# A change to a kernel

A Trainium2 kernel in raw Bass. Each change is traced through the code before it is run; then its result is given, and at the end why.

## The inputs

The reference program's inputs, by name, type and shape:

~~~text
x: float32 [100000, 16]
src: int32 [50000]
dst: int32 [50000]
edge_attr_2: float32 [50000, 2]
edge_attr_8: float32 [50000, 8]
edge_weight: float32 [50000]
node_vec1: float32 [100000, 1]
L0_gnn_weight: float32 [16]
L0_gnn_self_loop_weight: float32 []
L1_gnn_weight: float32 [4, 4, 16, 16]
L2_gnn_ln_g_n: float32 [16]
L2_gnn_ln_b_n: float32 [16]
L2_gnn_We_n: float32 [8, 128]
L2_gnn_be_n: float32 [128]
L2_gnn_Wr_n: float32 [16, 8]
L2_gnn_b_n: float32 [8]
L2_gnn_ln_g_r: float32 [16]
L2_gnn_ln_b_r: float32 [16]
L2_gnn_We_r: float32 [8, 128]
L2_gnn_be_r: float32 [128]
L2_gnn_Wr_r: float32 [16, 8]
L2_gnn_b_r: float32 [8]
L3_gnn_W_msg_tp: float32 [16, 8, 16]
L3_gnn_W_msg_lin: float32 [16, 16]
L3_gnn_W_upd_tp: float32 [16, 16, 16]
L3_gnn_W_upd_lin: float32 [16, 16]
~~~

## The kernel

This version passes the check below. Parts that the changes do not touch are left out, as marked.

~~~python
import concourse.bass as bass
from concourse import mybir
from contextlib import ExitStack
P = 128
N, E, D = 100000, 50000, 16
COLS = 784
NPAD = P * COLS
BC = 14
NB = COLS // BC
BW = BC * D
CH = 112
NCH = COLS // CH
CW = CH * D
PER = CH // BC
FULL = N // COLS
LAST = N - FULL * COLS
WIDE = FULL // 16 * 16
ET = E // P
REST = E - ET * P
EC = 392
VS, GS = 14, 28
NAT = ET + 1
T = 448
G = 8
GROUPS = T // G
RING = 4
ROUNDS = GROUPS // RING
FD, FS = 21, 13
D_EW, D_SRC, D_LO, D_HI, D_REV, D_FWD = 0, 1, 2, 3, 4, 12
S_FWD, S_UV, S_DST, S_LO, S_HI = 0, 8, 10, 11, 12
T2 = 8
A9 = T2 + 1
HALF = 8
ZW = 448
EPS = 1e-5
class Steps:
    def __init__(self, eng, sem):
        self.eng, self.sem, self.base, self.turn, self.per, self.k = eng, sem, 0, 0, 0, 0
    def begin(self, turn, per):
        self.turn, self.per, self.k = turn, per, 0
    def end(self, turns):
        assert self.k == self.per, (self.k, self.per)
        self.base += self.per * turns
        self.begin(0, 0)
    def close(self):
        self.base += self.k
        self.begin(0, 0)
    def did(self, instruction):
        self.k += 1
        instruction.then_inc(self.sem, 1)
    def settle(self):
        self.eng.wait_ge(self.sem, self.turn * self.per + (self.base + self.k))
def build_gnn(nc, x_in, src_in, dst_in, attr2_in, attr8_in, attr8_rev_in, ew_in, w0_in, slw_in, w1_in,
# ... lines 54 to 57 left out
    ALU, ACT, AX = mybir.AluOpType, mybir.ActivationFunctionType, mybir.AxisListType
    NORM_MSG = float((D * T2) ** -0.5)
    NORM_UPD = float((D * D) ** -0.5)
    NORM_LIN = float(D ** -0.5)
    ctx = ExitStack()
    with ctx:
        def sb(name, shape, dt=f32):
            return ctx.enter_context(nc.sbuf_tensor(name, shape, dt))
        def sem(name):
            return ctx.enter_context(nc.semaphore(name))
        table = nc.dram_tensor("table", (NPAD, D), f32)
        rec_by = [nc.dram_tensor("edges_by_dst", (P * T, FD), f32),
                  nc.dram_tensor("edges_by_src", (P * T, FS), f32)]
        scan = [nc.dram_tensor(f"scan{s}", (P, T * BW), f32) for s in range(2)]
# ... lines 72 to 75 left out
        work = sb("work", [P, 9216])
# ... lines 77 to 87 left out
        small = sb("small", [P, 5 * CH])
# ... lines 89 to 94 left out
        w0 = sb("w0", [P, D])
        slw1 = sb("slw1", [P, 1])
        gains = [sb(f"gain{s}", [P, 1]) for s in range(2)]
        shifts = [sb(f"shift{s}", [P, 1]) for s in range(2)]
# ... lines 99 to 103 left out
        wrraw = [sb(f"wrraw{s}", [P, D]) for s in range(2)]
        wuraw = sb("wuraw", [P, D])
        at = 0
        def stage(words, dt=f32):
            nonlocal at
            at += words
            ap = x[:, at - words:at]
            return ap.bitcast(dt) if dt != f32 else ap
        ids = [stage(EC, i32), stage(EC, i32)]
        ew_s = stage(EC)
        a2_s, a8_s, r8_s = stage(EC * 2), stage(EC * T2), stage(EC * T2)
        ki = [stage(EC, i32) for _ in range(6)]
        OH = h[:, 0:NB * EC // 2].bitcast(bf16).rearrange("p (j u) -> p j u", j=NB)
        JG = NB * GS
        before_g, value = work[:, 0:JG], work[:, JG:2 * JG]
        pre = [work[:, 2 * JG:3 * JG], work[:, 3 * JG:4 * JG]]
        wa = 4 * JG
        tiny = [work[:, wa + 64 * i:wa + 64 * i + NB] for i in range(4)]
        tiny_i = work[:, wa + 256:wa + 256 + NB].bitcast(i32)
        posf = [work[:, wa + 320 + 32 * i:wa + 320 + 32 * i + GS] for i in range(2)]
        posi = [work[:, wa + 384 + 32 * i:wa + 384 + 32 * i + GS].bitcast(i32) for i in range(6)]
        first128 = work[:, wa + 600:wa + 600 + P]
        first_col = work[:, wa + 728:wa + 729]
        onesf = work[:, wa + 730:wa + 730 + P]
        zeros = work[:, wa + 860:wa + 860 + ZW]
        iotaT = work[:, wa + 1310:wa + 1310 + T]
        hitT = work[:, wa + 1760:wa + 1760 + T]
        keyb = [work[:, wa + 2210 + 196 * s:wa + 2406 + 196 * s].bitcast(bf16) for s in range(2)]
        at_lo = [work[:, i * 1024:(i + 1) * 1024] for i in range(2)]
        spread = [work[:, 2048 + i * G * BW:2048 + (i + 1) * G * BW] for i in range(2)]
        acc = [work[:, 5632 + i * G * BW:5632 + (i + 1) * G * BW] for i in range(2)]
        tin = [work[:, i * CW:(i + 1) * CW] for i in range(2)]
        sq = [work[:, (2 + i) * CW:(3 + i) * CW] for i in range(2)]
        nat_at = 0
        def late(words):
            nonlocal nat_at
            nat_at += words
            return natD[:, nat_at - words:nat_at]
# ... lines 142 to 152 left out
        W4 = W1
        uA, tA = prod[:, 0:CW], prod[:, 0:CW]
        assert nat_at <= NAT * FD, nat_at
        sq2 = natS[:, 0:CW]
        small2 = natS[:, 4096:4096 + 4 * CH]
        wide = [natS[:, i * 1024:(i + 1) * 1024] for i in range(4)]
        rt = work[:, 0:2 * CW]
        tC, tD = work[:, 2 * CW:3 * CW], work[:, 3 * CW:4 * CW]
        halves = [work[:, 4 * CW + i * 512:4 * CW + (i + 1) * 512] for i in range(4)]
        psK = ctx.enter_context(nc.psum_tensor("psK", [P, 2048], f32))
        psX = ctx.enter_context(nc.psum_tensor("psX", [P, 2048], f32))
        psT = psX[:, 0:512]
        psP = [psX[:, 512:1024], psX[:, 1024:1536]]
        psR = psX[:, 1536:2048]
        raw = [psR[:, 256 + i * P:256 + (i + 1) * P] for i in range(2)]
        psQ = [psX[:, 0:1024], psX[:, 1024:2048]]
        masks = sem("masks")
        cleared = sem("cleared")
        ids_in = sem("ids_in")
        attrs_in = sem("attrs_in")
        small_in = sem("small_in")
        weights = sem("weights")
        x_in_sem = sem("x_in")
        unstaged = sem("unstaged")
        copied = sem("copied")
        zeroed = [sem(f"zeroed{s}") for s in range(2)]
        in_block = sem("in_block")
        counted = sem("counted")
        places = [sem(f"places{s}") for s in range(2)]
        firstT = sem("firstT")
        hits = sem("hits")
        kept = sem("kept")
        placed = [sem(f"placed{s}") for s in range(2)]
        expanded = sem("expanded")
        late_in = sem("late_in")
        w4_psum = sem("w4_psum")
        w4_ready = sem("w4_ready")
        stored = sem("stored")
        dve_step = sem("dve_step")
        names = ("taken", "bandT", "bandS", "prod", "used", "preact", "silu", "hats", "hatsraw",
                 "abs", "lo", "spread", "summed", "run")
        lacks = [("bandT", "bandS", "prod", "used", "preact", "silu", "hats", "hatsraw"),
                 ("taken", "preact", "silu"),
                 ("taken", "preact", "silu", "hats", "hatsraw"),
                 ("taken", "hats", "hatsraw")]
        ed = [{n: sem(f"e{l}_{n}") for n in names if n not in lacks[l]} for l in range(4)]
        gath = [sem(f"gath{k}") for k in range(RING)]
        rec_in = [sem(f"rec{k}") for k in range(RING)]
        run_out = [sem(f"out{p}") for p in range(2)]
        nnames = ("load0", "load1", "mixed", "relu", "took", "center", "square", "varsum", "sdev", "norm",
                  "floor", "center2", "square2", "varsum2", "store")
        lacks = [("load0", "load1", "mixed", "relu", "took", "floor", "center2", "square2", "varsum2"),
                 ("floor", "center2", "square2", "varsum2"), ("mixed", "varsum"),
                 ("mixed", "relu", "floor", "center2", "square2", "varsum2")]
        nd = [{n: sem(f"n{l}_{n}") for n in nnames if n not in lacks[l]} for l in range(4)]
        unames = ("loadA", "totalT", "totalS", "prod", "used", "half", "preact", "silu", "siluT", "siluS",
                  "update", "moved", "resid", "done")
        up = {n: sem(f"u_{n}") for n in unames}
        root_s = {n: sem(f"r_{n}") for n in ("rows", "rowsS", "sums", "added")}
        def v3(ap, f=D):
            return ap.rearrange("p (u f) -> p u f", f=f)
        def node_rows(t):
            return t.ap().rearrange("(p c) f -> p (c f)", p=P)
        def slots(s):
            return rec_by[s].ap().rearrange("(p t) f -> p (t f)", p=P)
        def at_chunk(t, c):
            return t[:, c * CW:(c + 1) * CW]
        FIELDS = [FD, FS]
        ORDER = [0, 1, 0, 1]
        LO, HI, ROW = [D_LO, S_LO], [D_HI, S_HI], [D_SRC, S_DST]
        def field(l, k, f, n=1):
            F = FIELDS[ORDER[l]]
            return v3(rec[k][:, 0:G * F], F)[:, :, f:f + n]
        GATHERED = 16 * G
        PAST_GATHERED = [l * ROUNDS * GATHERED for l in range(4)]
        PAST_REC = [l * ROUNDS * 16 for l in range(4)]
        PAST_OUT = [l * (GROUPS // 2) * 16 for l in range(4)]
        MASKS = 12
        CLEARED = 12
        IDS = 16 * 4
        ATTRS = 16 * 8
        SMALL = 16 * 2
        WEIGHTS = 16 * (2 + 8 * 13)
        LATE = 16 * 9
        NATIVE = 16 * NAT
        BLOCKS = [(0, 2), (2, 2), (4, 2), (6, 1)]
        QUADS = CH // 4
        DEEP = 4
        LAG = DEEP - 1
        def products(q):
            return (wide[q % DEEP].rearrange("p (u k i) -> p u k i", k=D, i=D),
                    halves[q % DEEP].rearrange("p (u k i) -> p u k i", k=D, i=D // 2))
        block = ctx.enter_context(nc.Block())
        @block.sync
        def _(sp):
            def load(o, i, signal):
                sp.dma_start(o, i).then_inc(signal, 16)
            sp.wait_ge(cleared, CLEARED)
            with nc.allow_non_contiguous_dma(reason="the last column of edges and small weights"):
                for t, a in zip(ids, (dst_in, src_in)):
# ... lines 253 to 259 left out
                def empty(s):
                    sp.dma_start(slots(s).rearrange("p (k w) -> p k w", w=ZW),
                                 zeros[:, None, :].to_broadcast([P, FIELDS[s] * T // ZW, ZW]))\
                        .then_inc(zeroed[s], 16)
                empty(0)
                load(w0[:, :], w0_in[None, :].to_broadcast([P, D]), small_in)
                load(slw1[:, :], slw_in[None, :].to_broadcast([P, 1]), small_in)
                sp.wait_ge(unstaged, 1)
                sp.wait_ge(copied, 6)
                for a, b in ((0, WIDE), (WIDE, FULL)):
                    load(x[a:b, :], x_in[a * COLS:b * COLS, :].rearrange("(p c) f -> p (c f)", c=COLS), x_in_sem)
# ... lines 271 to 289 left out
                for l in range(4):
                    s, e = ORDER[l], ed[l]
                    F = FIELDS[s]
                    def fetch(k, g):
                        sp.dma_start(rec[k][:, 0:G * F], slots(s)[:, bass.ds(g * (G * F), G * F)])\
                            .then_inc(rec_in[k], 16)
                    def keep_run(k, g):
                        sp.wait_ge(e["run"], G * g + G)
                        sp.dma_start(scan[l % 2].ap()[:, bass.ds(g * (G * BW), G * BW)], acc[k % 2])\
                            .then_inc(run_out[k % 2], 16)
                    if l < 2:
                        sp.wait_ge(placed[l], NATIVE)
                    for k in range(RING):
                        fetch(k, k)
# ... lines 304 to 307 left out
                    def refill(k, g):
                        sp.wait_ge(e["spread"], g + 1)
                        sp.wait_ge(e["lo"], g + 1)
                        fetch(k, g + RING)
                    refill(0, 0)
                    for k in range(1, RING):
                        refill(k, k)
                        keep_run(k - 1, k - 1)
                    for i in range(0, ROUNDS - 2):
                        for k in range(RING):
                            refill(k, i * RING + (RING + k))
                            keep_run((k - 1) % RING, i * RING + (RING + k - 1))
                    for g in range((ROUNDS - 1) * RING - 1, GROUPS):
                        keep_run(g % RING, g)
                    for p in range(2):
                        sp.wait_ge(run_out[p], PAST_OUT[l] + 16 * (GROUPS // 2))
                    for c in range(NCH):
                        if l < 3:
                            if c >= 2:
                                sp.wait_ge(nd[l + 1]["took"], c - 1)
                            to, signal = tin[c % 2], nd[l + 1][f"load{c % 2}"]
                        else:
                            if c >= 1:
                                sp.wait_ge(up["totalT"], c)
                            to, signal = tA, up["loadA"]
                        for j in range(0, PER):
                            t = sp.value_load(last[s][0:1, bass.ds(j + c * PER, 1)], min_val=0, max_val=T - 1)
                            sp.dma_start(to[:, bass.ds(j * BW, BW)], scan[l % 2].ap()[:, bass.ds(t * BW, BW)])\
                                .then_inc(signal, 16)
        @block.gpsimd
        def _(pool):
            pool.memset(ident[:, :], 0.0).then_inc(masks, 1)
            pool.memset(lower[:, :], 1.0).then_inc(masks, 1)
            pool.memset(rowmask[:, :], 1.0).then_inc(masks, 1)
            pool.memset(padmask[:, :], 1.0).then_inc(masks, 1)
# ... lines 343 to 359 left out
            def place(s):
                F, nat = FIELDS[s], (natD, natS)[s]
                pool.wait_ge(zeroed[s], 16)
                pool.wait_ge(copied, 6)
                for v in range(VS):
                    pool.wait_ge(places[s], v + 1)
                    for u in range(v * GS, min(v * GS + GS, NAT)):
                        n = REST if u == ET else P
                        pool.indirect_dma_start(
                            out=rec_by[s].ap(), out_offset=bass.IndirectOffsetOnAxis(ap=pos[s][0:n, u:u + 1], axis=0),
                            in_=nat[0:n, u * F:(u + 1) * F], in_offset=None).then_inc(placed[s], 16)
            place(0)
            for l in range(4):
# ... lines 373 to 375 left out
                def gather(k, i, first=False):
                    pool.wait_ge(rec_in[k], i * 16 + (PAST_REC[l] + 16))
                    if not first:
                        pool.wait_ge(used, i * RING + (k - RING + 1))
                    for u in range(G):
                        pool.indirect_dma_start(
                            out=rows[k][:, u * D:(u + 1) * D], out_offset=None, in_=table.ap(),
                            in_offset=bass.IndirectOffsetOnAxis(
                                ap=rec[k][:, u * F + f:u * F + f + 1].bitcast(i32), axis=0))\
                            .then_inc(gath[k], 16)
                pool.wait_ge(nd[l]["store"], 16 * NCH)
                for k in range(RING):
                    gather(k, 0, True)
# ... lines 389 to 393 left out
            def finish(c):
                xs = x[:, bass.ds(c * CW, CW)]
                pool.wait_ge(up["moved"], c + 1)
                pool.wait_ge(up["resid"], c + 1)
                nc.gpsimd.tensor_tensor(xs, xs, tC, ALU.add).then_inc(up["done"], 1)
            def update(c, first):
                xs = x[:, bass.ds(c * CW, CW)]
                for q in range(QUADS):
                    if q == 14 and not first:
                        finish(c - 1)
                    if q == 21:
                        nc.gpsimd.tensor_tensor(xs, xs, h[:, bass.ds(c * CW, CW)], ALU.add).then_inc(up["resid"], 1)
                    w, hf = products(q)
                    pool.wait_ge(up["used"], c * QUADS + (q + 1))
                    nc.gpsimd.tensor_tensor(hf, w[:, :, :, 0:8], w[:, :, :, 8:16], ALU.add).then_inc(up["half"], 1)
# ... lines 409 to 412 left out
        def _(pe):
            pe.wait_ge(masks, MASKS)
            def count(s):
# ... lines 416 to 425 left out
                pe.wait_ge(places[s], VS)
                nc.tensor.transpose(psK[:, 0:P], first128, ident[:, :]).then_inc(firstT, 1)
                pe.wait_ge(hits, s + 1)
                nc.tensor.matmul(psK[:, 512:512 + T], onesf, hitT, start=True, stop=True).then_inc(firstT, 1)
            count(0)
            count(1)
            pe.wait_ge(kept, 2)
            for l in range(4):
# ... lines 434 to 445 left out
                def sums(i, k, half, first=False):
# ... lines 447 to 451 left out
                    if not first:
                        pe.wait_ge(e["run"], q * G + (4 * half + 4 - G))
                    for t in range(4 * half, 4 * half + 4):
                        o = t // 2 * 512 + t % 2 * BW
# ... lines 456 to 458 left out
                def product(i, k, m, first):
                    g = i * RING + k
                    s, w = parts[m]
                    if m >= 2 or not first:
                        pe.wait_ge(e["used"], g * n + (m - 1))
                    nc.tensor.matmul(psP[m % 2][:, 0:w.shape[1]], featT[:, s * P:(s + 1) * P], w,
                                     start=True, stop=True).then_inc(e["prod"], 1)
                def root_rows(i, k):
                    pe.wait_ge(root_s["rows"], i * RING + (k + 1))
                    for b in range(BLOCKS[k][1]):
                        nc.tensor.transpose(psT[:, 256 + b * P:256 + (b + 1) * P], rootH[:, b * P:(b + 1) * P],
                                            ident[:, :])
                def root_products(i, k, first):
                    g = i * RING + k
                    pe.wait_ge(root_s["rowsS"], g + 1)
                    if not first:
                        pe.wait_ge(root_s["added"], g)
                    for b in range(BLOCKS[k][1]):
                        for s in range(2):
                            kk = nc.tensor.matmul(psR[:, b * P:(b + 1) * P],
                                                  rootT[:, (2 * s + b) * P:(2 * s + b + 1) * P],
                                                  Wroot[s], start=s == 0, stop=s == 1)
                    kk.then_inc(root_s["sums"], 1)
# ... lines 482 to 512 left out
            def sum_rows(c):
                pe.wait_ge(up["loadA"], c * (16 * PER) + 16 * PER)
                for b in range(CW // P):
                    k = nc.tensor.transpose(psK[:, b * P:(b + 1) * P], tA[:, b * P:(b + 1) * P], ident[:, :])
                k.then_inc(up["totalT"], 1)
            def silu_rows(c):
                pe.wait_ge(up["silu"], 2 * c + 2)
                for b in range(CW // P):
                    k = nc.tensor.transpose(psK[:, b * P:(b + 1) * P], tC[:, b * P:(b + 1) * P], ident[:, :])
                k.then_inc(up["siluT"], 1)
            def step_update(c):
                pe.wait_ge(up["siluS"], c + 1)
                for b in range(CW // P):
                    k = nc.tensor.matmul(psK[:, b * P:(b + 1) * P], rt[:, CW + b * P:CW + (b + 1) * P], Wfin,
                                         start=True, stop=True)
                k.then_inc(up["update"], 1)
            def step(c, first, last_one):
                for q in range(QUADS):
# ... lines 531 to 537 left out
                    if q == 15 and not last_one:
                        if not first:
                            pe.wait_ge(up["moved"], c)
                        else:
                            pe.wait_ge(up["totalS"], 2)
                        sum_rows(c + 1)
# ... lines 544 to 552 left out
            for c in range(1, NCH - 1):
                step(c, False, False)
            step(NCH - 1, False, True)
            silu_rows(NCH - 1)
            step_update(NCH - 1)
        @block.scalar
        def _(act):
            S = nc.scalar
            act.wait_ge(attrs_in, ATTRS)
            nd_, ns_ = v3(natD[:, :], FD), v3(natS[:, :], FS)
            S.activation(nd_[:, :, D_REV:D_REV + T2], v3(r8_s, T2)[:, 0:NAT, :], ACT.Copy).then_inc(copied, 1)
            S.activation(nd_[:, :, D_FWD + 1:D_FWD + A9], v3(a8_s, T2)[:, 0:NAT, :], ACT.Copy).then_inc(copied, 1)
            S.activation(nd_[:, :, D_EW], ew_s[:, 0:NAT], ACT.Copy).then_inc(copied, 1)
            S.activation(ns_[:, :, S_FWD:S_FWD + T2], v3(a8_s, T2)[:, 0:NAT, :], ACT.Copy).then_inc(copied, 1)
            S.activation(ns_[:, :, S_UV:S_UV + 2], v3(a2_s, 2)[:, 0:NAT, :], ACT.Copy).then_inc(copied, 1)
            sdevs = [small[:, 2 * CH:3 * CH], small[:, 3 * CH:4 * CH]]
            var = small[:, CH:2 * CH]
            total2, sdev2 = small2[:, 2 * CH:3 * CH], small2[:, 3 * CH:4 * CH]
            def square(n, c, which=""):
                act.wait_ge(n["center" + which], c + 1)
                S.activation(sq2 if which else sq[c % 2], at_chunk(h, c), ACT.Square).then_inc(n["square" + which], 1)
            def root(n, c):
                act.wait_ge(n["varsum"], c + 1)
                S.activation(sdevs[c % 2], var, ACT.Sqrt, bias=eps[:, :], scale=1.0 / D).then_inc(n["sdev"], 1)
            def store(n, c):
                act.wait_ge(n["norm"], c + 1)
                act.dma_start(at_chunk(node_rows(table), c), at_chunk(h, c)).then_inc(n["store"], 16)
            def nodes(l):
                n = nd[l]
                def relu(c):
                    act.wait_ge(n["mixed"], c + 1)
                    S.activation(tin[c % 2], tin[c % 2], ACT.Relu).then_inc(n["relu"], 1)
                if l == 2:
                    def root2(c):
                        act.wait_ge(n["varsum2"], c + 1)
                        S.activation(sdev2, total2, ACT.Sqrt).then_inc(n["sdev"], 1)
                    for c in range(NCH + 2):
                        if c >= 2:
                            root2(c - 2)
                        if c < NCH:
                            square(n, c)
                            if c:
                                act.wait_ge(n["center2"], c)
                            S.activation(uA, at_chunk(h, c), ACT.Relu).then_inc(n["relu"], 1)
                        if 1 <= c <= NCH:
                            square(n, c - 1, "2")
                        if c >= 2:
                            store(n, c - 2)
                    return
                if l == 1:
                    relu(0)
                for c in range(NCH + 1):
                    if l == 1 and c + 1 < NCH:
                        relu(c + 1)
                    if c:
                        root(n, c - 1)
                    if c < NCH:
                        square(n, c)
                    if c:
                        store(n, c - 1)
            def edges(l):
                e = ed[l]
                def hat_factors(i, k):
                    hv = hats[k % 2][:, :].rearrange("p (u c n) -> p u c n", c=2, n=4)
                    for m in range(4):
                        a = S.activation(hv[:, :, :, m], field(l, k, S_UV, 2), ACT.Abs, scale=1.5,
                                         bias=hatb[:, m:m + 1])
                    a.then_inc(e["hatsraw"], 1)
                    act.wait_ge(e["hatsraw"], i * RING + (k + 1))
                    S.activation(hats[k % 2][:, :], hats[k % 2][:, :], ACT.Relu, scale=-1.0, bias=one[:, :])\
                        .then_inc(e["hats"], 1)
                def partition_of(i, k, started):
                    par = k % 2
                    if started:
                        act.wait_ge(e["summed"], i * (RING * G) + (k - 1) * G)
                    for t in range(G):
                        a = S.activation(at_lo[par][:, t * P:(t + 1) * P], iota1[:, :], ACT.Abs,
                                         bias=field(l, k, LO[ORDER[l]])[:, t, :])
                    a.then_inc(e["abs"], 1)
                    act.wait_ge(e["abs"], i * RING + (k + 1))
                    S.activation(at_lo[par], at_lo[par], ACT.Relu, scale=-1.0, bias=one[:, :]).then_inc(e["lo"], 1)
                def root_rows(i, k):
                    o, nb = BLOCKS[k]
                    S.activation(rootH[:, 0:nb * P], h[:, bass.ds(i * (7 * P) + o * P, nb * P)], ACT.Copy)\
                        .then_inc(root_s["rows"], 1)
                def features(i, k):
                    act.wait_ge(e["bandT"], i * RING + (k + 1))
                    ps = psT[:, (k % 2) * P:(k % 2 + 1) * P]
                    if l == 2:
# ... lines 642 to 655 left out
                def group(i, k, started=True):
                    if l == 2 and k == 0:
                        root_rows(i, k)
                    if l:
                        features(i, k)
                    act.wait_ge(rec_in[k], i * 16 + (PAST_REC[l] + 16))
                    if l == 1:
                        hat_factors(i, k)
                    partition_of(i, k, started)
                    if l == 3:
                        act.wait_ge(e["preact"], i * RING + (k + 1))
                        S.activation(raw[k % 2], basis, ACT.Silu, scale=NORM_MSG).then_inc(e["silu"], 1)
                for k in range(RING):
                    group(0, k, k >= 2)
# ... lines 670 to 672 left out
            def expand():
                act.wait_ge(weights, WEIGHTS)
                for v in range(8):
                    m = rowmask[:, v:v + 1]
# ... lines 677 to 694 left out
            HW = CW // 2
            def copy_sums(c, half):
                S.activation(rt[:, half * HW:(half + 1) * HW], psK[:, half * HW:(half + 1) * HW], ACT.Copy)\
                    .then_inc(up["totalS"], 1)
            def silu(c, half):
                act.wait_ge(up["preact"], 2 * c + (half + 1))
                S.activation(tC[:, half * HW:(half + 1) * HW], tD[:, half * HW:(half + 1) * HW], ACT.Silu,
                             scale=NORM_UPD).then_inc(up["silu"], 1)
            def move(c, last_one=False):
                act.wait_ge(up["siluT"], c + 1)
                S.activation(rt[:, CW:2 * CW], psK[:, 0:CW], ACT.Copy).then_inc(up["siluS"], 1)
                if last_one:
                    return
                act.wait_ge(up["update"], c + 1)
                S.activation(tC, psK[:, 0:CW], ACT.Copy, scale=NORM_LIN).then_inc(up["moved"], 1)
            def store_out(c):
                for a, b in ((0, WIDE), (WIDE, FULL)):
                    act.dma_start(out[a * COLS:b * COLS, :].rearrange("(p c) f -> p (c f)", c=COLS)
                                  [:, bass.ds(c * CW, CW)], x[a:b, bass.ds(c * CW, CW)]).then_inc(stored, 16)
            def step(c, first, last_one):
                if not first:
                    silu(c - 1, 1)
                    move(c - 1)
                if not last_one:
                    act.wait_ge(up["totalT"], c + 2)
                    copy_sums(c + 1, 0)
                if not first:
                    act.wait_ge(up["done"], c)
                silu(c, 0)
                if not first:
                    store_out(c - 1)
                if not last_one:
                    act.wait_ge(up["prod"], c * QUADS + QUADS)
                    copy_sums(c + 1, 1)
            act.wait_ge(up["totalT"], 1)
            copy_sums(0, 0)
            copy_sums(0, 1)
# ... lines 732 to 736 left out
            move(NCH - 1, True)
            act.wait_ge(up["done"], NCH)
            store_out(NCH - 1)
            act.dma_start(out[FULL * COLS:N, :].rearrange("(p c) f -> p (c f)", p=1),
                          x[FULL:FULL + 1, 0:LAST * D]).then_inc(stored, 16)
            act.wait_ge(stored, 16 * (2 * NCH + 1))
        @block.vector
        def _(dve):
            V = nc.vector
            own = Steps(dve, dve_step)
            def clear(t, value=0.0):
                V.memset(t, value).then_inc(cleared, 1)
            for t in ids:
                clear(t[:, ET:EC].bitcast(f32))
# ... lines 751 to 764 left out
            def bc(ap, f=D):
                return ap[:, :, None].to_broadcast([P, ap.shape[1], f])
# ... lines 767 to 788 left out
            def sort(s):
# ... lines 790 to 792 left out
                V.tensor_tensor(OH[:, :, ET:EC], OH[:, :, ET:EC],
                                padmask[:, None, :].to_broadcast([P, NB, 2]), ALU.mult).then_inc(in_block, 1)
                A, B, C, I = tiny
                E4 = before_g.rearrange("p (b j g) -> p b j g", b=4, g=GS)
                all4 = psX[:, :].rearrange("p (b c) -> p b c", c=512)[:, :, 0:392]\
                    .rearrange("p b (j g) -> p b j g", g=GS)
                def b4(t):
                    return t.rearrange("p (b j) -> p b j", b=4)
# ... lines 801 to 809 left out
                a, b = C, I
                for m in (1, 2, 4, 8, 16, 32):
                    own.did(V.tensor_tensor(b[:, m:NB], a[:, m:NB], a[:, 0:NB - m], ALU.add))
                    own.did(V.tensor_copy(b[:, 0:m], a[:, 0:m]))
                    own.settle()
                    a, b = b, (A if b is I else I)
                own.did(V.tensor_scalar(last[s][:, :], a, -1.0, None, ALU.add))
                own.did(V.tensor_tensor(first128[:, 0:NB], a, C, ALU.subtract))
                own.settle()
                own.did(V.tensor_scalar(E4[:, :, :, 0], b4(first128[:, 0:NB]), 128.0, None, ALU.mult))
                own.settle()
                for g in range(1, GS):
                    own.did(V.tensor_tensor(E4[:, :, :, g], E4[:, :, :, g - 1], all4[:, :, :, g - 1], ALU.add))
                    own.settle()
                dve.wait_ge(counted, 2 * s + 2)
                own.did(V.tensor_tensor(pre[0].rearrange("p (b c) -> p b c", b=4),
                                        before_g.rearrange("p (b c) -> p b c", b=4),
                                        psK[:, :].rearrange("p (b c) -> p b c", c=512)[:, :, 0:392], ALU.add))
                own.settle()
                for v in range(VS):
                    hit = OH[:, :, v * GS:(v + 1) * GS]
                    now, nxt = v3(pre[v % 2], GS), v3(pre[(v + 1) % 2], GS)
                    own.did(V.tensor_tensor(v3(value, GS), hit, now, ALU.mult))
                    if v < VS - 1:
                        own.did(V.tensor_tensor(nxt, hit, now, ALU.add))
                    own.settle()
                    with nc.allow_low_precision(reason="one whole number below 2**24 and zeros"):
                        own.did(V.tensor_reduce(posi[0], value.rearrange("p (j g) -> p g j", g=GS), AX.X, ALU.add))
                    own.settle()
                    own.did(V.tensor_scalar(posi[1], posi[0], 127, None, ALU.bitwise_and))
                    own.did(V.tensor_scalar(posi[2], posi[0], 7, None, ALU.arith_shift_right))
                    own.settle()
                    V.scalar_tensor_tensor(pos[s][:, v * GS:(v + 1) * GS], posi[1], float(T), posi[2],
                                           ALU.mult, ALU.add).then_inc(places[s], 1)
                dve.wait_ge(masks, MASKS)
                dve.wait_ge(firstT, 2 * s + 1)
                own.did(V.tensor_copy(first_col, psK[:, 0:1]))
                own.settle()
                V.tensor_scalar(hitT, iotaT, first_col, None, ALU.is_equal).then_inc(hits, 1)
                dve.wait_ge(firstT, 2 * s + 2)
                V.tensor_scalar(keep[s][:, :], psK[:, 512:512 + T], -1.0, 1.0, ALU.mult, ALU.add).then_inc(kept, 1)
            means = [small[:, 0:CH], small[:, 4 * CH:5 * CH]]
            var, sdevs = small[:, CH:2 * CH], [small[:, 2 * CH:3 * CH], small[:, 3 * CH:4 * CH]]
            mean2, floor2, total2, sdev2 = [small2[:, i * CH:(i + 1) * CH] for i in range(4)]
            def load_wait(n, c):
                dve.wait_ge(n[f"load{c % 2}"], 16 * PER * (c // 2 + 1))
            def mean_of(t, m):
                own.did(V.tensor_reduce(m, v3(t), AX.X, ALU.add))
            def center(t, m, c, done):
                V.scalar_tensor_tensor(v3(at_chunk(h, c)), bc(m), -1.0 / D, v3(t), ALU.mult, ALU.add).then_inc(done, 1)
            def nodes(l):
                n = nd[l]
                if l == 2:
                    return nodes_twice(n)
                def mix(c):
                    load_wait(n, c)
                    V.scalar_tensor_tensor(tin[c % 2], at_chunk(h, c), slw1[:, :], tin[c % 2], ALU.mult, ALU.add)\
                        .then_inc(n["mixed"], 1)
                if l == 0:
                    dve.wait_ge(x_in_sem, 16 * 4)
                if l == 1:
                    mix(0)
                for c in range(NCH + 1):
                    if c < NCH:
                        xs = at_chunk(x, c)
                        if l == 1:
                            if c + 1 < NCH:
                                mix(c + 1)
                            dve.wait_ge(n["relu"], c + 1)
                            V.scalar_tensor_tensor(xs, tin[c % 2], 1.0, xs, ALU.min, ALU.add).then_inc(n["took"], 1)
                            dve.wait_ge(n["took"], c + 1)
                        if l == 3:
                            load_wait(n, c)
                            V.tensor_tensor(xs, xs, tin[c % 2], ALU.add).then_inc(n["took"], 1)
                            dve.wait_ge(n["took"], c + 1)
                        mean_of(xs, means[c % 2])
                    if c:
                        dve.wait_ge(n["square"], c)
                        V.tensor_reduce(var, v3(sq[(c - 1) % 2]), AX.X, ALU.add).then_inc(n["varsum"], 1)
                    if c < NCH:
                        own.settle()
                        center(xs, means[c % 2], c, n["center"])
                    if c:
                        sdev, hs = sdevs[(c - 1) % 2], at_chunk(h, c - 1)
                        dve.wait_ge(n["sdev"], c)
                        own.did(V.reciprocal(sdev, sdev))
                        own.settle()
                        V.scalar_tensor_tensor(v3(hs), v3(hs), 0.0, bc(sdev), ALU.max, ALU.mult).then_inc(n["norm"], 1)
                own.close()
            def nodes_twice(n):
                for c in range(NCH + 2):
                    if c < NCH:
                        xs = at_chunk(x, c)
                        load_wait(n, c)
                        V.tensor_tensor(xs, xs, tin[c % 2], ALU.add).then_inc(n["took"], 1)
                        dve.wait_ge(n["took"], c + 1)
                        mean_of(xs, means[c % 2])
                    if c >= 2:
                        dve.wait_ge(n["square2"], c - 1)
                        own.did(V.tensor_reduce(var, v3(sq2), AX.X, ALU.add))
                    if c < NCH or c >= 2:
                        own.settle()
                    if c >= 2:
                        V.scalar_tensor_tensor(total2, var, 1.0 / D, floor2, ALU.mult, ALU.add)\
                            .then_inc(n["varsum2"], 1)
                    if c < NCH:
                        center(xs, means[c % 2], c, n["center"])
                    if 1 <= c <= NCH:
                        dve.wait_ge(n["square"], c)
                        if c >= 2:
                            dve.wait_ge(n["varsum2"], c - 1)
                        own.did(V.tensor_reduce(var, v3(sq[(c - 1) % 2]), AX.X, ALU.add))
                        dve.wait_ge(n["relu"], c)
                        own.did(V.tensor_reduce(mean2, v3(uA), AX.X, ALU.add))
                        own.settle()
                        V.tensor_scalar(floor2, var, EPS / D, EPS * EPS, ALU.mult, ALU.add).then_inc(n["floor"], 1)
                        dve.wait_ge(n["floor"], c)
                        center(uA, mean2, c - 1, n["center2"])
                    if c >= 2:
                        hs = at_chunk(h, c - 2)
                        dve.wait_ge(n["sdev"], c - 1)
                        own.did(V.reciprocal(sdev2, sdev2))
                        own.settle()
                        V.tensor_tensor(v3(hs), v3(hs), bc(sdev2), ALU.mult).then_inc(n["norm"], 1)
                own.close()
            STEPS = [2, 3, 3, 1]
            def edges(l):
                s, e = ORDER[l], ed[l]
                def columns(i, k):
                    dve.wait_ge(rec_in[k], i * 16 + (PAST_REC[l] + 16))
                    own.did(V.tensor_tensor(v3(at_hi[k % 2][:, :], BC), iota14[:, None, :].to_broadcast([P, G, BC]),
                                            field(l, k, HI[s]).to_broadcast([P, G, BC]), ALU.is_equal))
                def spread_out(k):
                    par = k % 2
                    V.tensor_tensor(spread[par].rearrange("p (u c f) -> p u c f", c=BC, f=D),
                                    v3(at_hi[par][:, :], BC)[:, :, :, None].to_broadcast([P, G, BC, D]),
                                    v3(raw[par])[:, :, None, :].to_broadcast([P, G, BC, D]), ALU.mult)\
                        .then_inc(e["spread"], 1)
                def run(i, k, first=False, second=False):
                    q = i * RING + (k - 1)
                    par = (k - 1) % 2
                    for t in range(G):
# ... lines 952 to 955 left out
                        if t or not first:
                            dve.wait_ge(e["run"], q * G + t)
                        o = t // 2 * 512 + t % 2 * BW
                        was = acc[par][:, (t - 1) * BW:t * BW] if t else acc[1 - par][:, (G - 1) * BW:G * BW]
                        V.scalar_tensor_tensor(acc[par][:, t * BW:(t + 1) * BW], was,
                                               keep[s][:, bass.ds(q * G + t, 1)], psK[:, o:o + BW],
                                               ALU.mult, ALU.add).then_inc(e["run"], 1)
                def messages(i, k):
                    g = i * RING + k
                    par = k % 2
                    if l == 0:
                        dve.wait_ge(gath[k], i * GATHERED + (PAST_GATHERED[l] + GATHERED))
                        V.tensor_tensor(v3(raw[par]), v3(rows[k][:, :]),
                                        field(l, k, D_EW).to_broadcast([P, G, D]), ALU.mult).then_inc(e["taken"], 1)
                        columns(i, k)
                        dve.wait_ge(e["taken"], g + 1)
                        own.did(V.tensor_tensor(v3(raw[par]), v3(raw[par]),
                                                w0[:, None, :].to_broadcast([P, G, D]), ALU.mult))
                    elif l == 1:
# ... lines 975 to 981 left out
                        for m in range(4):
                            dve.wait_ge(e["prod"], g * 4 + (m + 1))
                            V.tensor_tensor(prod[:, m * 512:(m + 1) * 512].rearrange("p (u o k) -> p u o k", o=D, k=D),
                                            psP[m % 2].rearrange("p (u o k) -> p u o k", o=D, k=D),
                                            v3(basis)[:, 2 * m:2 * m + 2, None, :].to_broadcast([P, 2, D, D]),
                                            ALU.mult).then_inc(e["used"], 1)
                        dve.wait_ge(e["used"], g * 4 + 4)
                        own.did(V.tensor_reduce(v3(raw[par]), prod.rearrange("p (u o k) -> p u o k", o=D, k=D),
                                                AX.X, ALU.add))
                    elif l == 2:
                        columns(i, k)
                        for m in range(4):
# ... lines 994 to 996 left out
                            V.tensor_tensor(prod[:, m * 288:(m + 1) * 288]
                                            .rearrange("p (u o t) -> p u o t", o=HALF, t=A9),
                                            psP[m % 2][:, 0:288].rearrange("p (u o t) -> p u o t", o=HALF, t=A9),
                                            at.to_broadcast([P, 4, HALF, A9]), ALU.mult).then_inc(e["used"], 1)
                        dve.wait_ge(e["used"], g * 4 + 4)
                        dve.wait_ge(root_s["sums"], g + 1)
# ... lines 1003 to 1006 left out
                    else:
                        columns(i, k)
                        for m in range(2):
                            dve.wait_ge(e["prod"], g * 2 + (m + 1))
                            V.tensor_tensor(prod[:, m * 512:(m + 1) * 512].rearrange("p (u h j) -> p u h j", h=D, j=T2),
                                            psP[m % 2].rearrange("p (u h j) -> p u h j", h=D, j=T2),
                                            field(l, k, S_FWD, T2)[:, 4 * m:4 * m + 4, None, :]
                                            .to_broadcast([P, 4, D, T2]), ALU.mult).then_inc(e["used"], 1)
                        dve.wait_ge(e["used"], g * 2 + 2)
                        V.tensor_reduce(v3(basis), prod[:, 0:1024].rearrange("p (u h j) -> p u h j", h=D, j=T2),
# ... lines 1017 to 1031 left out
                def root(i, k):
                    o, nb = BLOCKS[k]
                    w = nb * P
                    xs = x[:, bass.ds(i * (7 * P) + o * P, w)]
                    g1 = i * RING + (k + 1)
                    dve.wait_ge(root_s["sums"], g1)
                    V.tensor_tensor(xs, xs, psR[:, 0:w], ALU.add).then_inc(root_s["added"], 1)
                    dve.wait_ge(root_s["added"], g1)
                    V.tensor_tensor(v3(xs), v3(xs), bias16[:, None, :].to_broadcast([P, nb * 8, D]), ALU.add)
# ... lines 1041 to 1077 left out
            def halved(c, q):
                dve.wait_ge(up["half"], c * QUADS + (q + 1))
                k = V.tensor_reduce(v3(tD[:, 64 * q:64 * q + 64]), products(q)[1], AX.X, ALU.add)
                if (q + 1) % (QUADS // 2) == 0:
                    k.then_inc(up["preact"], 1)
            def update(c, first):
                for q in range(QUADS):
                    dve.wait_ge(up["prod"], c * QUADS + (q + 1))
                    V.tensor_tensor(products(q)[0], psQ[q % 2].rearrange("p (u k i) -> p u k i", k=D, i=D),
                                    v3(h[:, bass.ds(c * CW + 64 * q, 64)])[:, :, None, :].to_broadcast([P, 4, D, D]),
                                    ALU.mult).then_inc(up["used"], 1)
                    if q >= LAG:
                        if q == LAG and not first:
# ... lines 1091 to 1103 left out
            xs = x[:, (NCH - 1) * CW:]
            V.scalar_tensor_tensor(xs, psK[:, 0:CW], NORM_LIN, xs, ALU.mult, ALU.add).then_inc(up["done"], 1)
_INS = ["x", "src", "dst", "edge_attr_2", "edge_attr_8", "edge_attr_8_reversed", "edge_weight", "L0_gnn_weight",
        "L0_gnn_self_loop_weight", "L1_gnn_weight", "L2_gnn_ln_g_n", "L2_gnn_ln_b_n", "L2_gnn_We_n",
# ... lines 1108 to 1110 left out
def kernel(**inputs):
# ... lines 1112 to 1118 left out
    for name in _INS:
# ... lines 1120 to 1122 left out
        args.append(nc.dram_tensor(f"in_{name}_dram", a.shape, _mybir.dt.from_np(a.dtype), kind="ExternalInput").ap())
    out = nc.dram_tensor("out_0_dram", (N, D), _mybir.dt.float32, kind="ExternalOutput").ap()
# ... lines 1125 to 1128 left out
~~~

## The check

Each version is built for the chip and then run in the instruction-level simulator with its race detector on. The run must end, and the outputs must be finite and agree with the reference within bounds. A version can fail by a data race, a semaphore race, a deadlock, NaN or inf, wrong values, a read of memory that it has not written, or a refusal by the build. The simulator fills memory that was never written with NaN and refuses most reads of bytes that still belong to an earlier tile.

## Change 1, to the kernel above

~~~diff
--- before.py
+++ after.py
@@ -116,7 +116,6 @@
         OH = h[:, 0:NB * EC // 2].bitcast(bf16).rearrange("p (j u) -> p j u", j=NB)
         JG = NB * GS
         before_g, value = work[:, 0:JG], work[:, JG:2 * JG]
-        pre = [work[:, 2 * JG:3 * JG], work[:, 3 * JG:4 * JG]]
         wa = 4 * JG
         tiny = [work[:, wa + 64 * i:wa + 64 * i + NB] for i in range(4)]
         tiny_i = work[:, wa + 256:wa + 256 + NB].bitcast(i32)
@@ -166,6 +165,10 @@
         psR = psX[:, 1536:2048]
         raw = [psR[:, 256 + i * P:256 + (i + 1) * P] for i in range(2)]
         psQ = [psX[:, 0:1024], psX[:, 1024:2048]]
+        pre = [ps[:, :].rearrange("p (b c) -> p b c", c=512)[:, :, 0:392] for ps in (psX, psK)]
+        mixb = psK[:, 0:CW]
+        means = [psX[:, i * CH:(i + 1) * CH] for i in range(2)]
+        sdevs = [psX[:, 512 + i * 512:512 + i * 512 + CH] for i in range(2)]
         masks = sem("masks")
         cleared = sem("cleared")
         ids_in = sem("ids_in")
@@ -199,11 +202,11 @@
         gath = [sem(f"gath{k}") for k in range(RING)]
         rec_in = [sem(f"rec{k}") for k in range(RING)]
         run_out = [sem(f"out{p}") for p in range(2)]
-        nnames = ("load0", "load1", "mixed", "relu", "took", "center", "square", "varsum", "sdev", "norm",
+        nnames = ("load0", "load1", "scaled", "mixed", "relu", "took", "center", "square", "varsum", "sdev", "norm",
                   "floor", "center2", "square2", "varsum2", "store")
-        lacks = [("load0", "load1", "mixed", "relu", "took", "floor", "center2", "square2", "varsum2"),
-                 ("floor", "center2", "square2", "varsum2"), ("mixed", "varsum"),
-                 ("mixed", "relu", "floor", "center2", "square2", "varsum2")]
+        lacks = [("load0", "load1", "scaled", "mixed", "relu", "took", "floor", "center2", "square2", "varsum2"),
+                 ("floor", "center2", "square2", "varsum2"), ("scaled", "mixed", "varsum"),
+                 ("scaled", "mixed", "relu", "floor", "center2", "square2", "varsum2")]
         nd = [{n: sem(f"n{l}_{n}") for n in nnames if n not in lacks[l]} for l in range(4)]
         unames = ("loadA", "totalT", "totalS", "prod", "used", "half", "preact", "silu", "siluT", "siluS",
                   "update", "moved", "resid", "done")
@@ -324,7 +327,7 @@
                     for c in range(NCH):
                         if l < 3:
                             if c >= 2:
-                                sp.wait_ge(nd[l + 1]["took"], c - 1)
+                                sp.wait_ge(nd[l + 1]["took" if l else "mixed"], c - 1)
                             to, signal = tin[c % 2], nd[l + 1][f"load{c % 2}"]
                         else:
                             if c >= 1:
@@ -565,7 +568,6 @@
             S.activation(nd_[:, :, D_EW], ew_s[:, 0:NAT], ACT.Copy).then_inc(copied, 1)
             S.activation(ns_[:, :, S_FWD:S_FWD + T2], v3(a8_s, T2)[:, 0:NAT, :], ACT.Copy).then_inc(copied, 1)
             S.activation(ns_[:, :, S_UV:S_UV + 2], v3(a2_s, 2)[:, 0:NAT, :], ACT.Copy).then_inc(copied, 1)
-            sdevs = [small[:, 2 * CH:3 * CH], small[:, 3 * CH:4 * CH]]
             var = small[:, CH:2 * CH]
             total2, sdev2 = small2[:, 2 * CH:3 * CH], small2[:, 3 * CH:4 * CH]
             def square(n, c, which=""):
@@ -579,9 +581,13 @@
                 act.dma_start(at_chunk(node_rows(table), c), at_chunk(h, c)).then_inc(n["store"], 16)
             def nodes(l):
                 n = nd[l]
+                def scaled(c):
+                    if c:
+                        act.wait_ge(n["took"], c)
+                    S.activation(mixb, at_chunk(h, c), ACT.Copy, scale=slw1[:, :]).then_inc(n["scaled"], 1)
                 def relu(c):
                     act.wait_ge(n["mixed"], c + 1)
-                    S.activation(tin[c % 2], tin[c % 2], ACT.Relu).then_inc(n["relu"], 1)
+                    S.activation(mixb, mixb, ACT.Relu).then_inc(n["relu"], 1)
                 if l == 2:
                     def root2(c):
                         act.wait_ge(n["varsum2"], c + 1)
@@ -600,10 +606,13 @@
                             store(n, c - 2)
                     return
                 if l == 1:
-                    relu(0)
+                    act.wait_ge(ed[0]["run"], GROUPS * G)
+                    scaled(0)
                 for c in range(NCH + 1):
-                    if l == 1 and c + 1 < NCH:
-                        relu(c + 1)
+                    if l == 1 and c < NCH:
+                        relu(c)
+                        if c + 1 < NCH:
+                            scaled(c + 1)
                     if c:
                         root(n, c - 1)
                     if c < NCH:
@@ -822,14 +831,14 @@
                     own.did(V.tensor_tensor(E4[:, :, :, g], E4[:, :, :, g - 1], all4[:, :, :, g - 1], ALU.add))
                     own.settle()
                 dve.wait_ge(counted, 2 * s + 2)
-                own.did(V.tensor_tensor(pre[0].rearrange("p (b c) -> p b c", b=4),
+                own.did(V.tensor_tensor(pre[0],
                                         before_g.rearrange("p (b c) -> p b c", b=4),
-                                        psK[:, :].rearrange("p (b c) -> p b c", c=512)[:, :, 0:392], ALU.add))
+                                        pre[1], ALU.add))
                 own.settle()
                 for v in range(VS):
-                    hit = OH[:, :, v * GS:(v + 1) * GS]
-                    now, nxt = v3(pre[v % 2], GS), v3(pre[(v + 1) % 2], GS)
-                    own.did(V.tensor_tensor(v3(value, GS), hit, now, ALU.mult))
+                    hit = OH[:, :, v * GS:(v + 1) * GS].rearrange("p (b j) g -> p b j g", b=4)
+                    now, nxt = [pre[(v + i) % 2].rearrange("p b (j g) -> p b j g", g=GS) for i in range(2)]
+                    own.did(V.tensor_tensor(value.rearrange("p (b j g) -> p b j g", b=4, g=GS), hit, now, ALU.mult))
                     if v < VS - 1:
                         own.did(V.tensor_tensor(nxt, hit, now, ALU.add))
                     own.settle()
@@ -848,8 +857,7 @@
                 V.tensor_scalar(hitT, iotaT, first_col, None, ALU.is_equal).then_inc(hits, 1)
                 dve.wait_ge(firstT, 2 * s + 2)
                 V.tensor_scalar(keep[s][:, :], psK[:, 512:512 + T], -1.0, 1.0, ALU.mult, ALU.add).then_inc(kept, 1)
-            means = [small[:, 0:CH], small[:, 4 * CH:5 * CH]]
-            var, sdevs = small[:, CH:2 * CH], [small[:, 2 * CH:3 * CH], small[:, 3 * CH:4 * CH]]
+            var = small[:, CH:2 * CH]
             mean2, floor2, total2, sdev2 = [small2[:, i * CH:(i + 1) * CH] for i in range(4)]
             def load_wait(n, c):
                 dve.wait_ge(n[f"load{c % 2}"], 16 * PER * (c // 2 + 1))
@@ -863,20 +871,18 @@
                     return nodes_twice(n)
                 def mix(c):
                     load_wait(n, c)
-                    V.scalar_tensor_tensor(tin[c % 2], at_chunk(h, c), slw1[:, :], tin[c % 2], ALU.mult, ALU.add)\
-                        .then_inc(n["mixed"], 1)
+                    dve.wait_ge(n["scaled"], c + 1)
+                    V.tensor_tensor(mixb, mixb, tin[c % 2], ALU.add).then_inc(n["mixed"], 1)
                 if l == 0:
                     dve.wait_ge(x_in_sem, 16 * 4)
-                if l == 1:
-                    mix(0)
                 for c in range(NCH + 1):
                     if c < NCH:
                         xs = at_chunk(x, c)
                         if l == 1:
-                            if c + 1 < NCH:
-                                mix(c + 1)
+                            mix(c)
                             dve.wait_ge(n["relu"], c + 1)
-                            V.scalar_tensor_tensor(xs, tin[c % 2], 1.0, xs, ALU.min, ALU.add).then_inc(n["took"], 1)
+                            V.scalar_tensor_tensor(xs, mixb, 1.0, xs, ALU.min, ALU.add)\
+                                .then_inc(n["took"], 1)
                             dve.wait_ge(n["took"], c + 1)
                         if l == 3:
                             load_wait(n, c)
~~~

### Trace

1. The diff, in order.
 - `pre` leaves `work` and becomes two `[P, 4, 392]` views, `psX` and `psK`.
 - New PSUM names: `mixb` = `psK[:, 0:1792]`; `means` at `psX` columns 0 and 112; `sdevs` at 512 and 1024.
 - Semaphore `scaled` is added, present only in `nd[1]`.
 - Sync: refilling `tin` for node layer 1 waits on `mixed` instead of `took`.
 - Scalar: the local `sdevs` goes; `scaled(c)` writes `mixb`; `relu` works on `mixb`; `ed[0]["run"]` is waited on first; the loop order changes.
 - Vector `sort`: the first sum takes `pre[0]` and `pre[1]` as they are, and the `hit`/`now`/`nxt` views become four-dimensional.
 - Vector nodes: local `means` and `sdevs` go; `mix` adds `tin` to `mixb`; `took` reads `mixb`; the look-ahead `mix(0)`, `mix(c + 1)` goes.

2. Shapes of `pre`. NB = 784/14 = 56, GS = 28 and JG = 1568 = 4 * 392. Each bank holds 14 groups of 28 columns, 1568 bytes out of 2048. `hit` splits its 56 rows into (4, 14); `value` splits into (4, 14, 28); `now` and `nxt` have the same shape. Three free dimensions already occur in `spread_out`. The element order b, j, g matches the old flat j, g order, so values are unchanged.

3. Are the operands legal? The first sum reads SBUF `before_g` and PSUM `pre[1]` and writes `pre[0]`. The multiply and the add read SBUF `hit` and one PSUM `now`. The Trainium skill's PSUM page allows a VectorE instruction at most one PSUM tensor input, and wants 4-byte writes: these are fp32. `nxt` is never the same buffer as `now`.

4. Is anything live in `psX` or `psK` overwritten in `sort`? The `E4` loop reads `all4` from `psX` and settles each trip. `counted >= 2*s+2` precedes the read of `psK`, and that sum settles before v = 0. v = 0 reads psX and writes psK; v = 1 reads psK and writes psX; v = 12 reads psX and writes psK; v = 13 only reads psK. Each trip settles before the next. The rank counts in `psK` have been consumed by the sum before v = 0 overwrites them.

5. Can TensorE touch those banks in the loop? After its counting lines it has `pe.wait_ge(places[s], VS)`. The fourteenth `places` follows the settled read of psK at v = 13. The transpose into `psK[:, 0:P]` is thus behind it. `count(1)` follows `pe.wait_ge(hits, 1)`, and `hits` comes after the whole loop, so psX is also released. The middle of `count` is not printed.

6. Do `means` in node layer 0 collide with `count(1)`? `OH` occupies `h[:, 0:10976]`, whereas `h` carries layer 0's result into layer 1 as the self-loop input. Sorting side 1 after `nodes(0)` would destroy it, so both sorts must precede `nodes(0)` in the working kernel. The vector queue then reaches `means` with its own sort reads finished and TensorE past its last count.

7. `means` later: `mean_of` reduces into bank 0, `own.settle()` follows, then `center` reads `bc(m)` from PSUM and `xs` from SBUF: one PSUM input. In `nodes_twice` the second `center` uses SBUF `mean2`. For edges of l >= 1, TensorE's feature transposes into `psT` need gathered rows; gathers wait for `store` = 16*7 = 112, and the last store follows the last `norm`, later than every mean.

8. `sdevs`: ScalarE writes bank 1 for even c and bank 2 for odd c. VectorE's `reciprocal` and `norm` for c-1 come after `sdev >= c`. Could root(c) collide with norm(c-1)? They are in different banks. Could root(c+1) collide with it, same bank? `store(n, c - 1)` on ScalarE waits `norm >= c` first. Bank 0 is never ScalarE's in the node phase, so means against sdev writes are in separate banks. `norm` has one PSUM input.

9. Leftovers of the preceding edge phase in psX: products are consumed by `used` instructions before the final `run`, and `features` output feeds those products. ScalarE's read of `psT` is therefore over before VectorE writes bank 0.

10. `mixb` at start. The last `sums` of edges 0 are read by `run`; its count reaches 56 * 8 = 448 = `GROUPS * G`, exactly what ScalarE awaits. Does that also cover `slw1`, which ScalarE now reads? No `small_in` wait is printed on ScalarE. The vector queue uses `w0` in edges 0, and `w0` and `slw1` share `small_in`, whose only safe value for `w0` is 32. All 448 runs follow that use, so the new wait carries the order. The same wait orders layer 0's `h`.

11. Handshake at c = 0: scaled = 1; `mix(0)` waits load0 >= 112 and scaled >= 1, mixed = 1; `relu(0)` makes relu = 1; `took` = 1; `scaled(1)` waits took >= 1. At c = 3: scaled is 4 from trip 2, mixed 4, relu 4, took 4, scaled 5, then root(2) waits varsum 3. VectorE reaches varsum 3 after square 3, issued in ScalarE's trip 2. It awaits sdev 3 only after center 4, and ScalarE needs no later vector result to give it. At c = 6: relu 7, no further scaled; c = 7 only drains. No cycle.

12. Does `scaled(c+1)` read `h` before it changes? VectorE overwrites chunk c+1 at `center`, after `mix(c+1)` has waited on scaled >= c+2. Chunk c+1 is untouched before. `mixb` covers all four psK banks, yet each of scaled, mix, relu, took is separated by a semaphore, so no two engines meet there.

13. `tin`: refill c >= 2 waits `mixed >= c-1`, that is mix(c-2) complete. `relu` and `took` no longer read `tin`, so the earlier release is sufficient. Layers 2 and 3 still use `took`.

14. Operands of the new node code: Copy with a `[P, 1]` scale is allowed, as the Trainium skill's ScalarE page lists per-partition scale operands. `mix` and `took` each have one PSUM input. Semaphore lists: `scaled` is excluded from layers 0, 2 and 3, where nothing waits on it.

15. Unseen: the place and timing of the `w4_psum` work on TensorE. The printed lines show no access of it to psX during a node phase; the verdict does not rest on a guess about it.

16. Weighing: no fault is found. The riskiest new access is ScalarE's first write of `mixb` over the edge sums in psK, closed by `act.wait_ge(ed[0]["run"], GROUPS * G)`. The forecast is that the version passes; the remaining risk is a hidden PSUM user in a node phase.

Verdict before the run: it passes the check (chance of passing: 80 in 100).

### Result

The version passed the check. It also gave the right result on a Trainium2 chip.

## Why change 1 passed

A near version failed with a data race:

~~~text
PsumBankConflict: PSUM bank conflict (core 0): Activation WRITE(psK) and the earlier DVE WRITE(psK) both use PSUM bank 3, partitions 0-31, and nothing orders them: the earlier instruction is DVE instruction #1132 and engine Activation is only synchronized with DVE instructions through #1131.
Prior Instruction I-25638 : DVE TensorReduce wait:S[n1_took]>=1 out=[dt.float32@psK_set+1792:[[2048, 128], [1, 112]]] in=[dt.float32@x_set:[[12544, 128], [16, 112], [1, 16]]] op=AluOpType.add axis=AxisListType.X  update:S[dve_step]++1
[cut]
~~~

From that version to this one (the hunks that bear on the fault; one other is left out):

~~~diff
--- before.py
+++ after.py
@@ -167,7 +167,7 @@
         psQ = [psX[:, 0:1024], psX[:, 1024:2048]]
         pre = [ps[:, :].rearrange("p (b c) -> p b c", c=512)[:, :, 0:392] for ps in (psX, psK)]
-        mixb = [psK[:, 0:CW], psX[:, 0:CW]]
-        means = [psK[:, CW + i * CH:CW + (i + 1) * CH] for i in range(2)]
-        sdevs = [psX[:, CW + i * CH:CW + (i + 1) * CH] for i in range(2)]
+        mixb = psK[:, 0:CW]
+        means = [psX[:, i * CH:(i + 1) * CH] for i in range(2)]
+        sdevs = [psX[:, 512 + i * 512:512 + i * 512 + CH] for i in range(2)]
         masks = sem("masks")
         cleared = sem("cleared")
@@ -583,10 +583,10 @@
                 n = nd[l]
                 def scaled(c):
-                    if c >= 2:
-                        act.wait_ge(n["took"], c - 1)
-                    S.activation(mixb[c % 2], at_chunk(h, c), ACT.Copy, scale=slw1[:, :]).then_inc(n["scaled"], 1)
+                    if c:
+                        act.wait_ge(n["took"], c)
+                    S.activation(mixb, at_chunk(h, c), ACT.Copy, scale=slw1[:, :]).then_inc(n["scaled"], 1)
                 def relu(c):
                     act.wait_ge(n["mixed"], c + 1)
-                    S.activation(mixb[c % 2], mixb[c % 2], ACT.Relu).then_inc(n["relu"], 1)
+                    S.activation(mixb, mixb, ACT.Relu).then_inc(n["relu"], 1)
                 if l == 2:
                     def root2(c):
@@ -609,11 +609,9 @@
                     act.wait_ge(ed[0]["run"], GROUPS * G)
                     scaled(0)
-                    scaled(1)
-                    relu(0)
                 for c in range(NCH + 1):
-                    if l == 1 and c + 1 < NCH:
-                        relu(c + 1)
-                    if l == 1 and c + 2 < NCH:
-                        scaled(c + 2)
+                    if l == 1 and c < NCH:
+                        relu(c)
+                        if c + 1 < NCH:
+                            scaled(c + 1)
                     if c:
                         root(n, c - 1)
~~~

In node layer 1, ScalarE may start `scaled(c+1)` as soon as `took` reaches c+1. VectorE's next instruction is `mean_of(xs, means[c % 2])`, with nothing ordering the two. They are safe only because `mixb = psK[:, 0:CW]` and `means` is in bank 0 of psX.

The near version had `means` at psK columns 1792 to 2015. Its `mixb[0]` ended at column 1791. Both are in bank 3, columns 1536 to 2047, without sharing a byte. The message names the reduce behind `n1_took>=1`, writing 112 columns at 1792: `means[0]` for chunk 0. The cut message does not identify the Activation. It is likely `scaled(2)`, which waited for `took` 1, likely #1131, while the reduce was #1132.

The rule is that engines using one bank and quadrant must be ordered even at disjoint columns. The Trainium skill's PSUM page states it, and the message reports a conflict by bank and partitions.

The near version also placed `sdevs` in bank 3 of psX beside `mixb[1]`. Now they occupy banks 1 and 2, so `root(c)` and `norm(c-1)` are in different banks. `store(n, c - 1)` waits for `norm` before `root(c+1)` reuses a bank. The single `mixb` is protected by `act.wait_ge(n["took"], c)`. This version also ran right on the chip; no chip run of the near one is shown.

The trace in hindsight. The forecast was right. Steps 8 and 12 decided it: means, standard deviations and `mixb` are in separate banks, and each hand-over of `mixb` has a semaphore. Step 16 ranked the first write of `mixb` as riskiest; the near run points instead to the later `scaled` beside `mean_of`, whose separation step 12 left implicit.

Step 11 is false in "load0 >= 112": PER = 112/14 = 8, so `mix(0)` waits for 16*8 = 128.

Step 6's order of the sorts, step 10's `small_in` wait and step 15's `w4_psum` work rested on left-out lines or inference. The race-checked pass shows no unordered access there in the simulator, and the chip run gave the right result.

To carry over. When per-chunk statistics and a large work buffer move into PSUM, compare whole 2 KiB banks rather than columns, and check each engine's next write after the semaphore that releases the other engine.
